# A change to a kernel

A Trainium2 kernel in Tile. Each change is traced through the code before it is run; then its result is given, and at the end why.

## The inputs

The reference program's inputs, by name, type and shape:

~~~text
x: float32 [12500, 128]
src: int32 [212500]
dst: int32 [212500]
edge_weight: float32 [212500]
L0_gnn_W1: float32 [128, 128]
L0_gnn_att_src1: float32 [4, 32]
L0_gnn_att_dst1: float32 [4, 32]
L0_gnn_bias1: float32 [128]
L0_gnn_W2: float32 [128, 128]
L0_gnn_att_src2: float32 [4, 32]
L0_gnn_att_dst2: float32 [4, 32]
L0_gnn_bias2: float32 [128]
L1_gnn_Wm: float32 [257, 128]
L1_gnn_bm: float32 [128]
L1_gnn_W1: float32 [256, 128]
L1_gnn_b1: float32 [128]
L1_gnn_W2: float32 [128, 128]
L1_gnn_b2: float32 [128]
~~~

## The kernel

This version passes the check below.

~~~python
from contextlib import ExitStack
import numpy as np
import concourse.bass as bass
import concourse.tile as tile
from concourse import mybir
from concourse._compat import with_exitstack
from concourse.bass import ds
F32 = mybir.dt.float32
I32 = mybir.dt.int32
BF = mybir.dt.bfloat16
AF = mybir.ActivationFunctionType
ALU = mybir.AluOpType
PSUM = bass.MemoryType.PSUM
DRAM = bass.MemoryType.DRAM
P = 128
N = 12500
E = 212500
H = 4
C = 32
T = 16
S = T * P
Q = 2024
NW = -(-E // Q)
NT = -(-N // P) + 1
NPAD = NT * P
FRONT = P
NCH = -(-E // S)
EPAD = -(-(FRONT + NCH * S + S + 2 * T) // P) * P
TAIL = 20000
BIG = 1.0e30
ROW = P + 2 * H
GROUPS = [1, 2, 4, 4, 4, 15, 15, 15, 15, 15, 15]
EARLY = 4
CHUNK = 6
ASIDE = {-1: [3, 2, 2, 2], 0: [2, 1, 1, 1, 1, 1, 1, 1, 1], 1: [1] * 16}
GAT = [0, 1, 0, 1, 0, 1, -1, -1, 0, 1, -1, 0, 1, 1, -1, 1]
GAT_TAIL = {-1: [0, 1, 0, 1, 0, 1, 0, 1, 0], 0: [1, 1, 2, 2, 2, 1, 1, 1, 1, 1]}
SAGE = [1, 0, 1, 0, 0, 1, 0, 0, -1, 0, -1, 0]
@with_exitstack
def body(ctx, tc, xT, xpad, src, dst, ew, W1, W1T, att, bias1, W2, W2T, bias2, Wm, bm, Wu, b1, Wo, b2, out):
    nc = tc.nc
    assert sum(GROUPS) == NW
    cst = ctx.enter_context(tc.tile_pool(name="cst", bufs=1))
    res = ctx.enter_context(tc.tile_pool(name="res", bufs=1))
    gp = ctx.enter_context(tc.tile_pool(name="gp", bufs=4))
    b2p = ctx.enter_context(tc.tile_pool(name="b2p", bufs=2))
    b6p = ctx.enter_context(tc.tile_pool(name="b6p", bufs=6))
    xp = ctx.enter_context(tc.tile_pool(name="xp", bufs=5))
    sp = ctx.enter_context(tc.tile_pool(name="sp", bufs=3))
    dp = ctx.enter_context(tc.tile_pool(name="dp", bufs=1, space=DRAM))
    ps = ctx.enter_context(tc.tile_pool(name="ps", bufs=2, space=PSUM))
    ps1 = ctx.enter_context(tc.tile_pool(name="ps1", bufs=1, space=PSUM))
    tab1 = dp.tile([NPAD, ROW], F32, name="tab1")
    tab2 = dp.tile([NPAD, ROW], F32, name="tab2")
    ytab = dp.tile([NPAD, P], F32, name="ytab")
    zctab = dp.tile([NPAD, 2 * P], F32, name="zctab")
    nc.scalar.preload_act_table_set("natural_log_exp_and_others")
    later = []
    def around(ap, off, n):
        return bass.AP(tensor=ap.tensor, offset=ap.offset + off, ap=[[T, P], [1, n]])
    def wtile(name, ap, shape, now=False):
        t = cst.tile(shape, F32, name=name)
        if now:
            nc.scalar.dma_start(t, ap)
        else:
            later.append((t, ap))
        return t
    def brow(name, ap):
        return wtile(name, bass.AP(tensor=ap.tensor, offset=ap.offset, ap=[[0, P], [1, P]]), [P, P])
    srcs = res.tile([P, NW, T], I32, name="srcs")
    nc.sync.dma_start(srcs[:, 0, :], around(src, FRONT, T))
    look = cst.tile([NW, 2, P + 1], I32, name="look")
    nc.sync.dma_start(look, bass.AP(tensor=dst.tensor, offset=dst.offset + FRONT - P,
                                    ap=[[Q, NW], [Q, 2], [1, P + 1]]))
    w1t = wtile("w1t", W1T, [P, P], True)
    attc = wtile("attc", att, [P, 4], True)
    w1e = cst.tile([P, ROW], F32, name="w1e")
    nc.scalar.dma_start(w1e[:, :P], W1)
    iota1 = cst.tile([P, P], F32, name="iota1")
    nc.gpsimd.iota(iota1, pattern=[[1, P]], base=1, channel_multiplier=0,
                   allow_small_or_imprecise_dtypes=True)
    pcol = cst.tile([P, 1], F32, name="pcol")
    nc.gpsimd.iota(pcol, pattern=[[0, 1]], base=1, channel_multiplier=1,
                   allow_small_or_imprecise_dtypes=True)
    qcol = cst.tile([P, 1], F32, name="qcol")
    nc.gpsimd.iota(qcol, pattern=[[0, 1]], base=0, channel_multiplier=Q,
                   allow_small_or_imprecise_dtypes=True)
    bmask = cst.tile([P, H], F32, name="bmask")
    nc.vector.memset(bmask, 0.0)
    for h in range(H):
        nc.vector.memset(bmask[h * C:(h + 1) * C, h:h + 1], 1.0)
    ident = cst.tile([P, P], F32, name="ident")
    nc.vector.tensor_scalar(ident, iota1, pcol, None, op0=ALU.is_equal)
    identb = cst.tile([P, P], BF, name="identb")
    nc.vector.tensor_copy(identb, ident)
    ones = cst.tile([P, P], F32, name="ones")
    nc.vector.memset(ones, 1.0)
    eps = cst.tile([P, 1], F32, name="eps")
    nc.vector.memset(eps, 1e-5)
    masks = cst.tile([P, 2], I32, name="masks")
    nc.vector.memset(masks[:, 0:1], -(1 << 8))
    nc.vector.memset(masks[:, 1:2], -(1 << 16))
    csm = []
    csl = []
    for i in range(2):
        t = cst.tile([H, P + 1], F32, name=f"csm{i}")
        nc.vector.memset(t[:, 0:1], -BIG)
        csm.append(t)
        t = cst.tile([P, P + 1], F32, name=f"csl{i}")
        nc.vector.memset(t[:, 0:1], -BIG)
        csl.append(t)
    def attention_columns(wt, we, k):
        amat = cst.tile([P, 2, H], F32, name=f"amat{k}")
        for i in range(2):
            nc.vector.tensor_scalar(amat[:, i, :], bmask, attc[:, k + i:k + i + 1], None, op0=ALU.mult)
        pa = ps1.tile([P, 512], F32, name="pa", tag="fin")
        nc.tensor.matmul(pa[:, :2 * H], wt, amat.rearrange("p a h -> p (a h)"), start=True, stop=True)
        nc.vector.tensor_copy(we[:, P:], pa[:, :2 * H])
    attention_columns(w1t, w1e, 0)
    nz = cst.tile([NW, 1], F32, name="nz")
    nc.vector.tensor_scalar(nz, pcol[:NW], 1.0, None, op0=ALU.is_gt)
    nwf = cst.tile([NW, 2], F32, name="nwf")
    nc.vector.tensor_tensor(nwf[:, 0:1], look[:, 0, P:], nz, op=ALU.mult)
    same = cst.tile([NW, 2, P], F32, name="same")
    nc.vector.tensor_tensor(same, look[:, :, :P], look[:, :, P:].to_broadcast([NW, 2, P]), op=ALU.is_equal)
    delta = cst.tile([NW, 2], F32, name="delta")
    nc.vector.tensor_reduce(delta, same, axis=mybir.AxisListType.X, op=ALU.add)
    wreg = cst.tile([NW, 2], I32, name="wreg")
    nc.vector.tensor_copy(wreg[:, 0:1], nwf[:, 0:1])
    nc.vector.tensor_tensor(wreg[:, 1:2], qcol[:NW], delta[:, 0:1], op=ALU.subtract)
    nwm1 = cst.tile([NW, 1], F32, name="nwm1")
    nc.vector.tensor_scalar(nwm1, nwf[:, 0:1], -1.0, None, op0=ALU.add)
    pnb = ps1.tile([P, 512], F32, name="pnb", tag="acc")
    nc.tensor.matmul(pnb[:, :NW], nwm1.to_broadcast([NW, P]), ident[:NW, :NW], start=True, stop=True)
    nbc = cst.tile([P, NW], F32, name="nbc")
    nc.vector.tensor_copy(nbc, pnb[:, :NW])
    flags = cst.tile([P, 3 + len(GROUPS)], F32, name="flags")
    nc.vector.memset(flags, 0.0)
    nc.vector.tensor_scalar(nwf[:, 1:2], look[:, 1, P:], float(N), None, op0=ALU.min)
    nc.vector.tensor_tensor(flags[:NW, 0:1], nwf[:, 1:2], nwf[:, 0:1], op=ALU.subtract)
    nc.vector.tensor_scalar(flags[:NW, 0:1], flags[:NW, 0:1], float(P), None, op0=ALU.is_gt)
    nc.vector.tensor_tensor(flags[:NW, 1:2], delta[:, 0:1], delta[:, 1:2], op=ALU.subtract)
    nc.vector.tensor_scalar(flags[:NW, 1:2], flags[:NW, 1:2], float(S - Q), None, op0=ALU.is_gt)
    nc.vector.tensor_scalar(flags[:NW, 2:3], delta[:, 0:1], float(P - 1), None, op0=ALU.is_gt)
    def reg(w, i, lo, hi, after):
        if w == 0:
            return 0
        with ExitStack() as st:
            if after is not None:
                st.enter_context(tc.issue_after(after.ins))
            return nc.sync.value_load(wreg[w:w + 1, i:i + 1], min_val=lo, max_val=hi)
    stored = []
    fetched = []
    def node_reg(w):
        return reg(w, 0, 0, N - 1, stored[-2] if len(stored) > 1 else None)
    def base_reg(w):
        return reg(w, 1, w * Q - P, w * Q, fetched[-3] if len(fetched) > 2 else None)
    class Window:
        pass
    every = {n: res.tile([P, NW, T], F32, name=n) for n in ("dl1", "dle", "neg", "isend", "leadn")}
    every["dlc"] = res.tile([P, NW], F32, name="dlc")
    every["u"] = res.tile([P, NW], F32, name="u")
    def edges(o, d, k, last=None):
        cur, prv, nxt = d[:, :, 1:T + 1], d[:, :, 0:T], d[:, :, 2:T + 2]
        shp = [P, k, T]
        nc.vector.tensor_tensor(o["isend"], cur, nxt, op=ALU.not_equal)
        if last is not None:
            nc.vector.tensor_tensor(o["isend"][:, 0, T - 1:], o["isend"][:, 0, T - 1:], last, op=ALU.max)
        nc.vector.tensor_tensor(o["neg"], cur, prv, op=ALU.is_equal)
        nc.vector.tensor_scalar(o["neg"], o["neg"], -1.0, BIG, op0=ALU.add, op1=ALU.mult)
        nc.vector.memset(o["neg"][:, :, 0:1], -BIG)
        lead = b2p.tile([P, max(GROUPS), T], F32, name="lead")[:, :k]
        nc.vector.tensor_tensor(lead, cur, d[:, :, 0:1].to_broadcast(shp), op=ALU.is_equal)
        nc.vector.tensor_scalar(o["leadn"], lead, -1.0, BIG, op0=ALU.add, op1=ALU.mult)
        u = o["u"]
        nc.vector.scalar_tensor_tensor(u, o["isend"][:, :, T - 1], -1.0, lead[:, :, T - 1],
                                       op0=ALU.add, op1=ALU.mult)
        nc.vector.scalar_tensor_tensor(u, u, 1.0, lead[:, :, 0], op0=ALU.add, op1=ALU.mult)
    def labels(o, d, k, before):
        nc.vector.tensor_tensor(o["dl1"], d[:, :, 1:T + 1], before[:, :, None].to_broadcast([P, k, T]),
                                op=ALU.subtract)
        nc.vector.tensor_tensor(o["dle"], o["dl1"], o["isend"], op=ALU.mult)
        nc.vector.tensor_tensor(o["dlc"], o["u"], o["dl1"][:, :, 0], op=ALU.mult)
    starts = [(gi, sum(GROUPS[:gi]), k) for gi, k in enumerate(GROUPS)]
    waiting = []
    def load_edges(gi, w0, k):
        d18 = b2p.tile([P, max(GROUPS), T + 2], I32, name="d18")
        for w in range(w0, w0 + k):
            r = FRONT + base_reg(w)
            if w:
                nc.sync.dma_start(srcs[:, w, :], around(src, r, T))
            fetched.append(nc.sync.dma_start(d18[:, w - w0, :], around(dst, r - 1, T + 2)))
        waiting.append((gi, w0, k, d18))
    def make_ready():
        gi, w0, k, d18 = waiting.pop(0)
        d = d18[:, :k]
        ws = slice(w0, w0 + k)
        o = {n: a[:, ws] for n, a in every.items()}
        edges(o, d, k)
        labels(o, d, k, nbc[:, ws])
        fall = b2p.tile([P, max(GROUPS), T], F32, name="fall")[:, :k]
        nc.vector.tensor_tensor(fall, d[:, :, 0:T], d[:, :, 1:T + 1], op=ALU.is_gt)
        nc.vector.tensor_reduce(flags[:, 3 + gi:4 + gi], fall, axis=mybir.AxisListType.XY, op=ALU.add)
    def more(w):
        if waiting:
            make_ready()
        for s in starts[2:]:
            if starts[s[0] - 1][1] == w:
                load_edges(*s)
    def window(w):
        o = Window()
        o.w = w
        o.src = srcs[:, w]
        o.dl1, o.dle, o.neg, o.isend, o.leadn = (every[n][:, w] for n in ("dl1", "dle", "neg", "isend", "leadn"))
        o.dlc = every["dlc"][:, w:w + 1]
        return o
    def own(layer, w, table):
        nr = node_reg(w)
        hn = b6p.tile([P, ROW], F32, name="hn")
        nc.sync.dma_start(hn, table[ds(nr, P), :])
        xn = None
        if layer == 2:
            xn = b6p.tile([P, P], F32, name="xn")
            nc.sync.dma_start(xn, xpad[ds(nr, P), :])
        return nr, hn, xn
    load_edges(*starts[0])
    hns = cst.tile([P, EARLY, ROW], F32, name="hns")
    first = []
    def load_own(w):
        nr = node_reg(w)
        nc.sync.dma_start(hns[:, w, :P], xpad[ds(nr, P), :])
        first.append((nr, hns[:, w], None))
    load_own(0)
    load_edges(*starts[1])
    for w in range(1, EARLY):
        load_own(w)
    make_ready()
    make_ready()
    chunks = [slice(k, min(k + CHUNK, NT)) for k in range(0, NT, CHUNK)]
    xcs = []
    def load_x(queue):
        c = chunks[len(xcs)]
        xc = xp.tile([P, CHUNK * P], F32, name="xc")
        queue.dma_start(xc[:, :(c.stop - c.start) * P], xT[:, c.start * P:c.stop * P])
        xcs.append(xc)
    for _ in range(5):
        load_x(nc.scalar)
    def table1():
        for ci, c in enumerate(chunks):
            n = c.stop - c.start
            st = sp.tile([P, CHUNK, ROW], F32, name="st")
            for k0 in range(0, n, 3):
                pt = ps.tile([P, 512], F32, name="pt", tag=("rt", "pe")[k0 // 3 % 2])
                for k in range(3):
                    nc.tensor.matmul(pt[:, k * ROW:(k + 1) * ROW], xcs[ci][:, (k0 + k) * P:(k0 + k + 1) * P], w1e,
                                     start=True, stop=True)
                to = st[:, k0:k0 + 3].rearrange("p k r -> p (k r)")
                if k0:
                    nc.vector.tensor_copy(to, pt[:, :3 * ROW])
                else:
                    nc.scalar.activation(to, pt[:, :3 * ROW], AF.Copy)
                if k0 + 3 == n:
                    kept = nc.sync.dma_start(tab1[c.start * P:c.stop * P, :].rearrange("(k p) r -> p k r", p=P), st[:, :n])
                    if len(xcs) < len(chunks):
                        load_x(nc.sync)
                if ci == 8 and not k0:
                    attention_columns(w2t, w2e, 2)
                yield
        with tc.issue_after(kept.ins):
            for a in later:
                nc.sync.dma_start(*a)
    w2t = wtile("w2t", W2T, [P, P], True)
    w2e = cst.tile([P, ROW], F32, name="w2e")
    nc.scalar.dma_start(w2e[:, :P], W2)
    bias1c = wtile("bias1c", bias1.rearrange("(p o) -> p o", o=1), [P, 1], True)
    bias2b = brow("bias2b", bias2)
    bmr = wtile("bmr", bm.rearrange("(o p) -> o p", o=1), [1, P])
    b2r = wtile("b2r", b2.rearrange("(o p) -> o p", o=1), [1, P])
    wwb = brow("wwb", Wm[2 * P:2 * P + 1, :])
    wsd = wtile("wsd", Wm[0:2 * P, :].rearrange("(k p) f -> p k f", p=P), [P, 2, P])
    wu = wtile("wu", Wu.rearrange("(k p) f -> p k f", p=P), [P, 2, P])
    wo = wtile("wo", Wo, [P, P])
    b1c = wtile("b1c", b1.rearrange("(p o) -> p o", o=1), [P, 1])
    zrow = b2p.tile([P, 2 * P], F32, name="zrow", tag="zc")
    nc.vector.memset(zrow, 0.0)
    for k in range(2):
        rows = slice(NPAD - (k + 1) * P, NPAD - k * P)
        later += [(tab2[rows, :], zrow[:, :ROW]), (ytab[rows, :], zrow[:, :P]), (zctab[rows, :], zrow)]
    def gather(table, win, n):
        g = gp.tile([P, T, ROW], F32, name="g")
        for t in range(T):
            nc.gpsimd.indirect_dma_start(
                out=g[:, t, :n], out_offset=None, in_=table,
                in_offset=bass.IndirectOffsetOnAxis(ap=win.src[:, t:t + 1], axis=0))
        return g
    def split(x7, n):
        v = x7.rearrange("p s h t -> p s (h t)") if len(x7.shape) > 3 else x7
        vi = v.bitcast(I32)
        nc.vector.tensor_tensor(vi[:, 1:3], vi[:, 0:1].to_broadcast([P, 2, n]),
                                masks[:, :, None].to_broadcast([P, 2, n]), op=ALU.bitwise_and)
        nc.vector.tensor_tensor(v[:, 3:7:3], v[:, 0:2], v[:, 1:3], op=ALU.subtract)
        return v.bitcast(BF)[:, 0:7:3, 1::2]
    def onehot(r, of, t0, t1):
        k = t1 - t0
        nc.vector.tensor_tensor(r[:, t0:t1], iota1[:, None, :].to_broadcast([P, k, P]),
                                of[:, t0:t1, None].to_broadcast([P, k, P]), op=ALU.is_equal)
    def layernorm(o, r):
        st6 = b2p.tile([P, 6], F32, name="st6")
        nc.vector.bn_stats(st6, r)
        mv = b2p.tile([P, 2], F32, name="mv")
        nc.vector.bn_aggr(mv, st6)
        y = b2p.tile([P, 1], F32, name="y")
        nc.scalar.activation(y, mv[:, 1:2], AF.Ln, bias=eps)
        nc.scalar.activation(y, y, AF.Exp, scale=-0.5)
        v = b2p.tile([P, 1], F32, name="v")
        nc.vector.tensor_scalar(v, mv[:, 1:2], 1e-5, None, op0=ALU.add)
        a = b2p.tile([P, 1], F32, name="nr")
        nc.vector.scalar_tensor_tensor(a, y, y, v, op0=ALU.mult, op1=ALU.mult)
        nc.vector.tensor_scalar(a, a, -0.5, 1.5, op0=ALU.mult, op1=ALU.add)
        nc.vector.tensor_tensor(y, y, a, op=ALU.mult)
        nc.vector.tensor_scalar(o, r, mv[:, 0:1], y, op0=ALU.subtract, op1=ALU.mult)
    def transposed(x, name, func=AF.Copy, **kw):
        pt = ps1.tile([P, 512], F32, name="p" + name, tag="fin")
        nc.tensor.transpose(pt[:, :P], x, ident)
        o = b2p.tile([P, P], F32, name=name)
        nc.scalar.activation(o, pt[:, :P], func, **kw)
        return o
    def self_logits(es, hn):
        z0 = b6p.tile([P, H], F32, name="z0")
        nc.vector.tensor_tensor(z0, hn[:, P:P + H], hn[:, P + H:P + 2 * H], op=ALU.add)
        nc.vector.scalar_tensor_tensor(es, z0, 0.2, z0, op0=ALU.mult, op1=ALU.max)
    def attend(win, g, hn, state=None):
        ax = b6p.tile([P, 7, H], F32, name="ax")
        nc.scalar.activation(ax[:, 0], hn[:, P + H:P + 2 * H], AF.Copy)
        ad3 = split(ax, H)
        if state is None:
            m0 = b6p.tile([P, H], F32, name="es")
            self_logits(m0, hn)
            o0 = hn[:, :P]
        else:
            m0, o0 = state[:, P + H:], state[:, :P]
        yield
        rb = b2p.tile([P, T, P], BF, name="rb")
        rt = b2p.tile([P, T, P], BF, name="rt")
        for q in range(0, T, 8):
            onehot(rb, win.dl1, q, q + 8)
            pt = ps.tile([P, 8, P], BF, name="ptr", tag="rt")
            for t in range(8):
                nc.tensor.transpose(pt[:, t, :], rb[:, q + t, :], identb)
            nc.scalar.activation(rt[:, q:q + 8, :].rearrange("p t e -> p (t e)"),
                                 pt.rearrange("p t e -> p (t e)"), AF.Copy)
            yield
        sm = ps.tile([P, 4, P], F32, name="sm", tag="sm")
        nc.tensor.transpose(sm[:H, 0, :], win.leadn[:, T - 1:].to_broadcast([P, H]), ident)
        p1 = ps.tile([P, T, 3 * H], F32, name="p1", tag="pe")
        for t in range(T):
            nc.tensor.matmul(p1[:, t, :], rt[:, t, :], ad3, start=True, stop=True)
        pas = b2p.tile([H, P], F32, name="pas")
        nc.scalar.activation(pas, sm[:H, 0, :], AF.Copy)
        n64 = b6p.tile([P, H, T], F32, name="n64")
        nc.scalar.activation(n64, win.neg[:, None, :].to_broadcast([P, H, T]), AF.Copy)
        fx = b2p.tile([P, 7, H + 1, T], F32, name="fx")
        nc.scalar.activation(fx[:, 0, H], win.isend, AF.Copy)
        r = b2p.tile([P, T, P], F32, name="r")
        nc.scalar.activation(r.rearrange("p t e -> p (t e)"), rb.rearrange("p t e -> p (t e)"), AF.Copy)
        yield
        z = b2p.tile([P, H, T], F32, name="z")
        nc.vector.tensor_reduce(z.rearrange("p h t -> p t h"), p1.rearrange("p t (k h) -> p t h k", k=3),
                                axis=mybir.AxisListType.X, op=ALU.add)
        nc.vector.tensor_tensor(z, z, g[:, :, P:P + H].rearrange("p t h -> p h t"), op=ALU.add)
        e = b2p.tile([P, H, T], F32, name="e")
        zf, ef = z.rearrange("p h t -> p (h t)"), e.rearrange("p h t -> p (h t)")
        nc.vector.scalar_tensor_tensor(ef, zf, 0.2, zf, op0=ALU.mult, op1=ALU.max)
        f = b2p.tile([P, H, T], F32, name="f")
        nc.vector.tensor_tensor_scan(f.rearrange("p h t -> p (h t)"),
                                     n64.rearrange("p h t -> p (h t)"), ef, -BIG,
                                     op0=ALU.add, op1=ALU.max)
        nc.tensor.transpose(sm[:H, 1, :], f[:, :, T - 1], ident)
        yield
        cs = csm[win.w % 2]
        nc.vector.tensor_tensor_scan(cs[:, 1:], pas, sm[:H, 1, :], -BIG, op0=ALU.add, op1=ALU.max)
        nc.tensor.transpose(sm[:, 2, :H], cs[:, :P], ident[:H, :H])
        yield
        t1 = b2p.tile([P, H, T], F32, name="t1")
        nc.vector.tensor_tensor(t1, sm[:, 2, :H, None].to_broadcast([P, H, T]),
                                win.leadn[:, None, :].to_broadcast([P, H, T]), op=ALU.add)
        nc.vector.tensor_tensor(t1, t1, f, op=ALU.max)
        nc.vector.tensor_tensor(fx[:, 0, :H], t1, win.isend[:, None, :].to_broadcast([P, H, T]), op=ALU.mult)
        f3 = split(fx, (H + 1) * T)
        m3 = sm[:, 3, :3 * (H + 1)]
        for t in range(T):
            nc.tensor.matmul(m3, rb[:, t, :], f3[:, :, t::T], start=(t == 0), stop=(t == T - 1),
                             skip_group_check=True)
        yield
        hb = b6p.tile([P, 1], F32, name="hb")
        nc.vector.tensor_scalar(hb, m3[:, H:H + 1], -1.0, BIG, op0=ALU.add, op1=ALU.mult)
        m = b6p.tile([P, H], F32, name="m")
        nc.vector.tensor_reduce(m, m3.rearrange("p (k h) -> p h k", k=3)[:, :H],
                                axis=mybir.AxisListType.X, op=ALU.add)
        mxs = b6p.tile([P, 7, H], F32, name="mxs")
        mx = mxs[:, 0]
        nc.vector.scalar_tensor_tensor(mx, m, hb, m0, op0=ALU.add, op1=ALU.max)
        mx3 = split(mxs, H)
        p2 = ps.tile([P, T, 3 * H], F32, name="p2", tag="pe")
        for t in range(T):
            nc.tensor.matmul(p2[:, t, :], rt[:, t, :], mx3, start=True, stop=True)
        yield
        p2v = b2p.tile([P, H, T], F32, name="p2v")
        nc.vector.tensor_reduce(p2v.rearrange("p h t -> p t h"), p2.rearrange("p t (k h) -> p t h k", k=3),
                                axis=mybir.AxisListType.X, op=ALU.add)
        d = b2p.tile([P, H, T], F32, name="d")
        nc.vector.tensor_tensor(d, e, p2v, op=ALU.min)
        nc.vector.tensor_tensor(d, d, p2v, op=ALU.subtract)
        nc.scalar.activation(g[:, :, P:P + H], d.rearrange("p h t -> p t h"), AF.Exp)
        yield
        gh = g[:, :, :P].rearrange("p t (h c) -> p t h c", h=H)
        acc = ps1.tile([P, 512], F32, name="acc", tag="acc")
        def weigh(t0, t1):
            nc.vector.tensor_tensor(gh[:, t0:t1], gh[:, t0:t1],
                                    g[:, t0:t1, P:P + H, None].to_broadcast([P, t1 - t0, H, C]), op=ALU.mult)
        def add(t0, t1):
            for t in range(t0, t1):
                nc.tensor.matmul(acc[:, :P + H], r[:, t, :], g[:, t, :P + H], start=(t == 0), stop=False,
                                 skip_group_check=True)
        so = b2p.tile([P, P + H], F32, name="so")
        w0 = so[:, P:]
        nc.vector.tensor_tensor(w0, m0, mx, op=ALU.subtract)
        nc.scalar.activation(w0, w0, AF.Exp)
        weigh(0, 4)
        weigh(4, 8)
        add(0, 2)
        yield
        weigh(8, 12)
        weigh(12, T)
        add(2, 6)
        yield
        nc.vector.tensor_tensor(so[:, :P].rearrange("p (h c) -> p h c", h=H),
                                o0.rearrange("p (h c) -> p h c", h=H),
                                w0[:, :, None].to_broadcast([P, H, C]), op=ALU.mult)
        if state is not None:
            nc.vector.tensor_tensor(w0, w0, state[:, P:P + H], op=ALU.mult)
        add(6, 10)
        yield
        add(10, T)
        nc.tensor.matmul(acc[:, :P + H], ident, so, start=False, stop=True, skip_group_check=True)
        yield acc, mx
    def row_of_2(acc, nr):
        o = normalised(acc)
        yield
        ot = transposed(o, "ot", AF.Relu, bias=bias1c)
        yield
        pf = ps1.tile([P, 512], F32, name="pf", tag="fin")
        nc.tensor.matmul(pf[:, :ROW], ot, w2e, start=True, stop=True)
        row = b2p.tile([P, ROW], F32, name="row")
        nc.scalar.activation(row, pf[:, :ROW], AF.Copy)
        stored.append(nc.sync.dma_start(tab2[ds(nr, P), :], row))
        yield
    def row_of_3(acc, nr, xn):
        o = normalised(acc)
        yield
        nc.vector.tensor_tensor(o, o, bias2b, op=ALU.add)
        nc.vector.scalar_tensor_tensor(o, o, 0.0, xn, op0=ALU.max, op1=ALU.add)
        zc = b2p.tile([P, 3, P], F32, name="zc")
        layernorm(zc[:, 0, :], o)
        yield
        zt = transposed(zc[:, 0, :], "zt")
        pf = ps1.tile([P, 512], F32, name="pf", tag="fin")
        nc.tensor.matmul(pf[:, :2 * P], zt, wsd.rearrange("p k f -> p (k f)"), start=True, stop=False,
                         skip_group_check=True)
        nc.tensor.matmul(pf[:, :P], ones[:1], bmr, start=False, stop=True, skip_group_check=True)
        nc.scalar.activation(zc[:, 1:].rearrange("p k f -> p (k f)"), pf[:, :2 * P], AF.Copy)
        nc.sync.dma_start(ytab[ds(nr, P), :], zc[:, 2, :])
        stored.append(nc.sync.dma_start(zctab[ds(nr, P), :], zc[:, :2].rearrange("p k f -> p (k f)")))
        yield
    def normalised(acc):
        den = b6p.tile([P, H], F32, name="den")
        nc.vector.tensor_scalar(den, acc[:, P:P + H], 1e-16, None, op0=ALU.add)
        nc.vector.reciprocal(den, den)
        o = b2p.tile([P, P], F32, name="o")
        nc.vector.tensor_tensor(o.rearrange("p (h c) -> p h c", h=H),
                                acc[:, :P].rearrange("p (h c) -> p h c", h=H),
                                den[:, :, None].to_broadcast([P, H, C]), op=ALU.mult)
        return o
    def message(win, g, t):
        nc.vector.scalar_tensor_tensor(g[:, t, :P], wwb, win.ew[:, t:t + 1], g[:, t, :P],
                                       op0=ALU.mult, op1=ALU.add)
    def running(win, g, t):
        if t + 1 < T:
            message(win, g, t + 1)
        if t:
            nc.vector.scalar_tensor_tensor(g[:, t, :P], g[:, t - 1, :P], win.neg[:, t:t + 1], g[:, t, :P],
                                           op0=ALU.add, op1=ALU.max)
    def largest(win, g, fresh=True):
        nc.scalar.activation(g[:, :, P], ones[:, :T], AF.Copy)
        pm = ps.tile([P, 4, P], F32, name="pm", tag="rt")
        nc.tensor.matmul(pm[:, 0, :], win.leadn[:, T - 1:].to_broadcast([P, P]), ident, start=True, stop=True)
        pas = b2p.tile([P, P], F32, name="pasl")
        nc.scalar.activation(pas, pm[:, 0, :], AF.Copy)
        rc = b2p.tile([P, 1, P], F32, name="rc")
        onehot(rc, win.dlc, 0, 1)
        re = b2p.tile([P, T, P], F32, name="re", tag="r")
        onehot(re, win.dle, 0, 8)
        yield
        onehot(re, win.dle, 8, T)
        yield
        acc = ps1.tile([P, 512], F32, name="acc", tag="acc")
        if fresh:
            message(win, g, 0)
        for t in range(T):
            if fresh:
                running(win, g, t)
            nc.tensor.matmul(acc[:, :P + 1], re[:, t, :], g[:, t, :P + 1], start=(t == 0), stop=(t == T - 1),
                             skip_group_check=True)
            if t % 4 == 3:
                yield
        pc = ps.tile([P, 4, P], F32, name="pc", tag="sm")
        nc.tensor.transpose(pc[:, 0, :], g[:, T - 1, :P], ident)
        yield
        cs = csl[win.w % 2]
        nc.vector.tensor_tensor_scan(cs[:, 1:], pas, pc[:, 0, :], -BIG, op0=ALU.add, op1=ALU.max)
        nc.tensor.transpose(pc[:, 1, :], cs[:, :P], ident)
        yield
        ci = b2p.tile([P, P + 1], F32, name="ci")
        nc.scalar.activation(ci[:, P:], ones[:, :1], AF.Copy)
        nc.scalar.activation(ci[:, :P], pc[:, 1, :], AF.Copy)
        nc.tensor.matmul(pc[:, 2:4, :].rearrange("p k f -> p (k f)")[:, :P + 1], rc[:, 0, :], ci,
                         start=True, stop=True)
        a = b2p.tile([P, P + 1], F32, name="a")
        nc.scalar.activation(a, acc[:, :P + 1], AF.Copy)
        yield
        hb = b6p.tile([P, 1], F32, name="hbl")
        nc.vector.tensor_scalar(hb, pc[:, 3, 0:1], -1.0, BIG, op0=ALU.add, op1=ALU.mult)
        nc.vector.scalar_tensor_tensor(a[:, :P], pc[:, 2, :], hb, a[:, :P], op0=ALU.add, op1=ALU.max)
        yield a
    def row_of_out(a, zc, nr):
        nc.vector.scalar_tensor_tensor(a[:, :P], zc[:, 1, :], a[:, P:], a[:, :P], op0=ALU.mult, op1=ALU.add)
        zt = transposed(zc[:, 0, :], "ztl")
        at = transposed(a[:, :P], "at")
        yield
        ph = ps1.tile([P, 512], F32, name="ph", tag="fin")
        nc.tensor.matmul(ph[:, :P], wu[:, 0, :], zt, start=True, stop=False)
        nc.tensor.matmul(ph[:, :P], wu[:, 1, :], at, start=False, stop=True)
        ht = b2p.tile([P, P], F32, name="ht")
        nc.scalar.activation(ht, ph[:, :P], AF.Relu, bias=b1c)
        po = ps1.tile([P, 512], F32, name="po", tag="fin")
        nc.tensor.matmul(po[:, :P], ones[:1], b2r, start=True, stop=False)
        nc.tensor.matmul(po[:, :P], ident, zc[:, 0, :], start=False, stop=False)
        nc.tensor.matmul(po[:, :P], ht, wo, start=False, stop=True)
        yield
        rr = b2p.tile([P, P], F32, name="rr")
        layernorm(rr, po[:, :P])
        stored.append(nc.sync.dma_start(out[ds(nr, P), :], rr))
        yield
    def run(order, tail, fetch, stages, before=lambda w: None, aside=()):
        got, live, n = {}, {}, dict.fromkeys(ASIDE, 0)
        for i in range(-3, NW + 2):
            if i + 3 < NW:
                got[i + 3] = fetch(i + 3)
            for lag in tail.get(i - NW, order):
                w = i - lag
                if 0 <= w < NW:
                    if w not in live:
                        before(w)
                        live[w] = stages(w, got.pop(w))
                    next(live[w], None)
                    if i in ASIDE and aside:
                        for _ in range(ASIDE[i][n[i]] if n[i] < len(ASIDE[i]) else 0):
                            next(aside, None)
                        n[i] += 1
        for gen in live.values():
            assert next(gen, live) is live
    def own_z(w):
        nr = node_reg(w)
        et = b6p.tile([P, T], F32, name="et")
        fetched.append(nc.sync.dma_start(et, around(ew, FRONT + base_reg(w), T)))
        zc = b6p.tile([P, 2, P], F32, name="zcl")
        nc.sync.dma_start(zc.rearrange("p k f -> p (k f)"), zctab[ds(nr, P), :])
        return nr, zc, et
    def to_h(x, k):
        def turned(k0):
            m = min(3, k - k0)
            px = ps.tile([P, 512], F32, name="px", tag="rt")
            for i in range(m):
                nc.tensor.transpose(px[:, i * P:(i + 1) * P], x[:, k0 + i, :P], ident)
            xt = b2p.tile([P, 3 * P], F32, name="xt")[:, :m * P]
            nc.scalar.activation(xt, px[:, :m * P], AF.Copy)
            return xt
        nxt = turned(0)
        for k0 in range(0, k, 3):
            m = min(3, k - k0)
            xt, nxt = nxt, turned(k0 + 3) if k0 + 3 < k else None
            ph = ps.tile([P, 512], F32, name="phx", tag="pe")
            for i in range(m):
                nc.tensor.matmul(ph[:, i * ROW:(i + 1) * ROW], xt[:, i * P:(i + 1) * P], w1e,
                                 start=True, stop=True)
            nc.vector.tensor_copy(x[:, k0:k0 + m, :], ph[:, :m * ROW].rearrange("p (k r) -> p k r", r=ROW))
    def gat(layer, w, table, mine):
        nr, hn, xn = mine
        win = window(w)
        early = layer == 1 and w < EARLY
        g = gather(xpad, win, P) if early else gather(table, win, ROW)
        if early and w == 1:
            to_h(hns[:, 1:], EARLY - 1)
        for i, step in enumerate(attend(win, g, hn)):
            if step is None:
                yield
            if early and i == 2:
                to_h(g, T)
        acc, _ = step
        yield
        yield from row_of_2(acc, nr) if layer == 1 else row_of_3(acc, nr, xn)
    def sage(w, mine):
        nr, zc, et = mine
        win = window(w)
        win.ew = et
        for step in largest(win, gather(ytab, win, P)):
            if step is None:
                yield
        yield from row_of_out(step, zc, nr)
    with tc.manual_schedule(engines={mybir.EngineType.DVE, mybir.EngineType.PE, mybir.EngineType.Activation}):
        aside = table1()
        for _ in range(3):
            next(aside)
        to_h(hns[:, :1], 1)
        run(GAT, GAT_TAIL, lambda w: first[w] if w < EARLY else own(1, w, tab1), lambda w, mine: gat(1, w, tab1, mine), more, aside)
        run(GAT, GAT_TAIL, lambda w: own(2, w, tab2), lambda w, mine: gat(2, w, tab2, mine))
        run(SAGE, {}, own_z, sage)
    bad = cst.tile([P, 2], F32, name="bad")
    nc.vector.tensor_reduce(bad[:, 0:1], flags, axis=mybir.AxisListType.X, op=ALU.add)
    pb = ps1.tile([P, 512], F32, name="pb", tag="fin")
    nc.tensor.matmul(pb[:, :1], ones, bad[:, 0:1], start=True, stop=True)
    nc.vector.tensor_scalar(bad[:, 1:2].bitcast(I32), pb[:, :1], 1.0, None, op0=ALU.min)
    esrc = dp.tile([EPAD, 1], I32, name="esrc")
    edst = dp.tile([EPAD, 1], I32, name="edst")
    eew = dp.tile([EPAD, 1], F32, name="eew")
    count = dp.tile([NPAD, 1], F32, name="count")
    rank = dp.tile([EPAD, 1], F32, name="rank")
    states = [dp.tile([NPAD, P + 2 * H], F32, name=f"state{i}") for i in (1, 2)]
    states.append(dp.tile([NPAD, P + 1], F32, name="state3"))
    def column(name, ap, dtype):
        t = b2p.tile([P, 1], dtype, name=name)
        nc.sync.dma_start(t, ap.rearrange("(p o) -> p o", o=1) if len(ap.shape) == 1 else ap)
        return t
    def take(name, table, k):
        t = b2p.tile([P, 1], F32, name=name)
        nc.gpsimd.indirect_dma_start(out=t, out_offset=None, in_=table,
                                     in_offset=bass.IndirectOffsetOnAxis(ap=k, axis=0))
        return t
    def put(table, k, t):
        nc.gpsimd.indirect_dma_start(out=table, out_offset=bass.IndirectOffsetOnAxis(ap=k, axis=0),
                                     in_=t, in_offset=None)
    def sort():
        for to, of in ((edst, dst), (esrc, src), (eew, ew)):
            nc.sync.dma_start(to.rearrange("(p k) o -> p (k o)", p=P), of.rearrange("(p k) -> p k", p=P))
        rows = count.rearrange("(k p) o -> k (p o)", p=P)
        n = b2p.tile([P, P], F32, name="n", tag="o")
        nc.vector.memset(n, 0.0)
        nc.sync.dma_start(rows, n[:NT])
        with tc.For_i(FRONT, FRONT + NCH * S, P) as i:
            d = column("d1", dst[ds(i, P)], I32)
            k = b2p.tile([P, 1], I32, name="k1")
            nc.vector.tensor_scalar(k, d, float(NPAD - 1), None, op0=ALU.min)
            kf = b2p.tile([P, 1], F32, name="kf")
            nc.vector.tensor_copy(kf, k)
            before = take("before", count, k)
            pk = ps1.tile([P, 512], F32, name="pk", tag="fin")
            nc.tensor.matmul(pk[:, :P], kf.to_broadcast([P, P]), ident, start=True, stop=True)
            eq = b2p.tile([P, 2, P], F32, name="eq", tag="zc")
            nc.vector.tensor_scalar(eq[:, 0, :], pk[:, :P], kf, None, op0=ALU.is_equal)
            nc.vector.scalar_tensor_tensor(eq[:, 1, :], iota1, pcol, eq[:, 0, :], op0=ALU.is_lt, op1=ALU.mult)
            more = b2p.tile([P, 2], F32, name="more")
            nc.vector.tensor_reduce(more, eq, axis=mybir.AxisListType.X, op=ALU.add)
            nc.vector.tensor_tensor(more, more, before.to_broadcast([P, 2]), op=ALU.add)
            put(count, k, more[:, 0:1])
            nc.sync.dma_start(rank[ds(i, P), :], more[:, 1:2])
        c = b2p.tile([P, P], F32, name="c", tag="o")
        nc.sync.dma_start(c[:NT], rows)
        upto = b2p.tile([P, P], F32, name="upto", tag="ot")
        nc.vector.tensor_tensor_scan(upto[:NT], ones[:NT], c[:NT], 0.0, op0=ALU.mult, op1=ALU.add)
        nc.vector.tensor_tensor(c[:NT], upto[:NT], c[:NT], op=ALU.subtract)
        later = b2p.tile([P, P], F32, name="later", tag="zt")
        nc.vector.tensor_scalar(later, iota1, pcol, None, op0=ALU.is_gt)
        pk = ps1.tile([P, 512], F32, name="pk", tag="fin")
        nc.tensor.matmul(pk[:NT, :1], later[:NT, :NT], upto[:NT, P - 1:], start=True, stop=True)
        nc.vector.tensor_scalar(c[:NT], c[:NT], pk[:NT, :1], float(FRONT), op0=ALU.add, op1=ALU.add)
        nc.sync.dma_start(rows, c[:NT])
        with tc.For_i(FRONT, FRONT + NCH * S, P) as i:
            d = column("d1", dst[ds(i, P)], I32)
            s = column("s1", src[ds(i, P)], I32)
            e = column("e1", ew[ds(i, P)], F32)
            k = b2p.tile([P, 1], I32, name="k1")
            nc.vector.tensor_scalar(k, d, float(NPAD - 1), None, op0=ALU.min)
            first = take("before", count, k)
            of = column("of", rank[ds(i, P), :], F32)
            to = b2p.tile([P, 1], I32, name="to")
            nc.vector.tensor_tensor(to, first, of, op=ALU.add)
            put(edst, to, d)
            put(esrc, to, s)
            put(eew, to, e)
    def chunks(table, width, once, each):
        with tc.For_i(0, NCH, 1) as c:
            r = FRONT + c * S
            d18 = b2p.tile([P, max(GROUPS), T + 2], I32, name="d18")
            nc.sync.dma_start(d18[:, 0, :], around(edst, r - 1, T + 2))
            nc.sync.dma_start(srcs[:, 0, :], around(esrc, r, T))
            et = b6p.tile([P, T], F32, name="et")
            nc.sync.dma_start(et, around(eew, r, T))
            lohi = b2p.tile([P, 2], I32, name="lohi")
            nc.sync.dma_start(lohi, bass.AP(tensor=edst.tensor, offset=edst.offset + r - 1,
                                            ap=[[0, P], [S, 2]]))
            nc.vector.tensor_scalar(lohi, lohi, 0.0, float(NPAD - 1), op0=ALU.max, op1=ALU.min)
            nc.vector.tensor_scalar(lohi, lohi, 7, None, op0=ALU.arith_shift_right)
            nc.vector.tensor_scalar(nbc[:, 0:1], lohi[:, 0:1], float(P), -1.0, op0=ALU.mult, op1=ALU.add)
            nc.vector.tensor_scalar(lohi[:, 1:2], lohi[:, 1:2], 1.0, None, op0=ALU.add)
            o = {n: a[:, 0:1] for n, a in every.items()}
            edges(o, d18[:, :1], 1, ident[:, P - 1:])
            win = window(0)
            win.ew = et
            g = gather(table, win, width)
            once(win, g)
            b0 = nc.values_load(lohi[0:1, 0:1], min_val=0, max_val=NT - 1)
            b1 = nc.values_load(lohi[0:1, 1:2], min_val=1, max_val=NT)
            with tc.For_i(b0, b1, 1) as b:
                labels(o, d18[:, :1], 1, nbc[:, 0:1])
                nc.vector.tensor_scalar(nbc[:, 0:1], nbc[:, 0:1], float(P), None, op0=ALU.add)
                each(win, g, b * P)
    def rows_at(name, ap, nr, width):
        t = b6p.tile([P, width], F32, name=name)
        nc.sync.dma_start(t, ap[ds(nr, P), :])
        return t
    def gat_general(layer):
        table, keep = (tab1, tab2)[layer - 1], states[layer - 1]
        with tc.For_i(0, NPAD, P) as nr:
            hn = rows_at("hn", table, nr, ROW)
            st = b2p.tile([P, P + 2 * H], F32, name="gst")
            nc.vector.tensor_copy(st[:, :P], hn[:, :P])
            nc.vector.memset(st[:, P:P + H], 1.0)
            self_logits(st[:, P + H:], hn)
            nc.sync.dma_start(keep[ds(nr, P), :], st)
        def each(win, g, nr):
            hn = rows_at("hn", table, nr, ROW)
            old = b2p.tile([P, P + 2 * H], F32, name="gst")
            nc.sync.dma_start(old, keep[ds(nr, P), :])
            g2 = gp.tile([P, T, ROW], F32, name="g2", tag="g")
            nc.scalar.activation(g2, g, AF.Copy)
            for step in attend(win, g2, hn, old):
                pass
            acc, mx = step
            new = b2p.tile([P, P + 2 * H], F32, name="gst2")
            nc.vector.tensor_copy(new[:, :P + H], acc[:, :P + H])
            nc.vector.tensor_copy(new[:, P + H:], mx)
            nc.sync.dma_start(keep[ds(nr, P), :], new)
            for _ in (row_of_2(acc, nr) if layer == 1 else
                      row_of_3(acc, nr, rows_at("xn", xpad, nr, P))):
                pass
        chunks(table, ROW, lambda win, g: None, each)
    def sage_general():
        keep = states[2]
        zs = b2p.tile([P, P + 1], F32, name="a")
        nc.vector.memset(zs[:, :P], -BIG)
        nc.vector.memset(zs[:, P:], 0.0)
        with tc.For_i(0, NPAD, P) as nr:
            nc.sync.dma_start(keep[ds(nr, P), :], zs)
        def once(win, g):
            message(win, g, 0)
            for t in range(T):
                running(win, g, t)
        def each(win, g, nr):
            old = b2p.tile([P, P + 1], F32, name="ci")
            nc.sync.dma_start(old, keep[ds(nr, P), :])
            zc = rows_at("zcl", zctab, nr, 2 * P).rearrange("p (k f) -> p k f", f=P)
            for a in largest(win, g, fresh=False):
                pass
            no = b6p.tile([P, 1], F32, name="hb")
            nc.vector.tensor_scalar(no, a[:, P:], -1.0, BIG, op0=ALU.add, op1=ALU.mult)
            nc.vector.scalar_tensor_tensor(old[:, :P], a[:, :P], no, old[:, :P], op0=ALU.add, op1=ALU.max)
            nc.vector.tensor_tensor(old[:, P:], old[:, P:], a[:, P:], op=ALU.max)
            nc.sync.dma_start(keep[ds(nr, P), :], old)
            nc.vector.tensor_scalar(a[:, :P], old[:, :P], old[:, P:], None, op0=ALU.mult)
            nc.vector.tensor_copy(a[:, P:], old[:, P:])
            for _ in row_of_out(a, zc, nr):
                pass
        chunks(ytab, P, once, each)
    with tc.If(nc.values_load(bad[0:1, 1:2].bitcast(I32), min_val=0, max_val=1) > 0):
        sort()
        gat_general(1)
        gat_general(2)
        sage_general()
def kernel(x, src, dst, edge_weight, L0_gnn_W1, L0_gnn_att_src1, L0_gnn_att_dst1, L0_gnn_bias1, L0_gnn_W2,
           L0_gnn_att_src2, L0_gnn_att_dst2, L0_gnn_bias2, L1_gnn_Wm, L1_gnn_bm, L1_gnn_W1, L1_gnn_b1,
           L1_gnn_W2, L1_gnn_b2):
    import concourse.bacc as bacc
    from concourse.bass_utils import run_bass_kernel_spmd
    x, src, dst, edge_weight = (np.asarray(a) for a in (x, src, dst, edge_weight))
    def padded(a, fill_front, fill_tail):
        f = np.full((FRONT,), fill_front, a.dtype)
        t = np.full((EPAD - FRONT - E,), fill_tail, a.dtype)
        return np.concatenate([f, a, t])
    xp = np.concatenate([x, np.zeros((NPAD - N, P), x.dtype)])
    arrays = {
        "xT": np.ascontiguousarray(xp.T),
        "xpad": xp,
        "src": padded(src, 0, 0),
        "dst": padded(dst, -1, TAIL),
        "ew": padded(edge_weight, 0, 0),
        "W1": np.asarray(L0_gnn_W1),
        "W1T": np.ascontiguousarray(np.asarray(L0_gnn_W1).T),
        "att": np.stack([np.asarray(a).reshape(P) for a in
                         (L0_gnn_att_src1, L0_gnn_att_dst1, L0_gnn_att_src2, L0_gnn_att_dst2)], 1),
        "bias1": np.asarray(L0_gnn_bias1),
        "W2": np.asarray(L0_gnn_W2),
        "W2T": np.ascontiguousarray(np.asarray(L0_gnn_W2).T),
        "bias2": np.asarray(L0_gnn_bias2),
        "Wm": np.asarray(L1_gnn_Wm),
        "bm": np.asarray(L1_gnn_bm),
        "Wu": np.asarray(L1_gnn_W1),
        "b1": np.asarray(L1_gnn_b1),
        "Wo": np.asarray(L1_gnn_W2),
        "b2": np.asarray(L1_gnn_b2),
    }
    nc = bacc.Bacc("TRN2", target_bir_lowering=False, num_devices=1)
    feed, args = {}, {}
    for name, a in arrays.items():
        feed[f"in_{name}_dram"] = a
        args[name] = nc.dram_tensor(f"in_{name}_dram", a.shape, mybir.dt.from_np(a.dtype),
                                    kind="ExternalInput").ap()
    args["out"] = nc.dram_tensor("out_dram", (NPAD, P), F32, kind="ExternalOutput").ap()
    with tile.TileContext(nc) as tc:
        body(tc, **args)
    r = run_bass_kernel_spmd(nc, [feed], core_ids=[0])
    return r.results[0]["out_dram"][:N]
~~~

## The check

Each version is built for the chip and then run in the instruction-level simulator with its race detector on. The run must end, and the outputs must be finite and agree with the reference within bounds. A version can fail by a data race, a semaphore race, a deadlock, NaN or inf, wrong values, a read of memory that it has not written, or a refusal by the build. The simulator fills memory that was never written with NaN and refuses most reads of bytes that still belong to an earlier tile. Tile gives a tile its slot at its first write; tiles of one tag take their slots in the order in which the code first writes them, while other ready work may be reordered; a deadlock over slots is found when the kernel is built.

## Change 1, to the kernel above

~~~diff
--- before.py
+++ after.py
@@ -32,7 +32,10 @@
 GROUPS = [1, 2, 4, 4, 4, 15, 15, 15, 15, 15, 15]
 EARLY = 4
 CHUNK = 6
-ASIDE = {-1: [3, 2, 2, 2], 0: [2, 1, 1, 1, 1, 1, 1, 1, 1], 1: [1] * 16}
+LAG = 1
+FINACC = True
+TAGS = ('fin', 'acc') if FINACC else ('rt', 'pe')
+ASIDE = {-1: [3, 3, 3, 2], 0: [1,1,1,1,1,2,2,2,2], 1:[1]*16}
 GAT = [0, 1, 0, 1, 0, 1, -1, -1, 0, 1, -1, 0, 1, 1, -1, 1]
 GAT_TAIL = {-1: [0, 1, 0, 1, 0, 1, 0, 1, 0], 0: [1, 1, 2, 2, 2, 1, 1, 1, 1, 1]}
 SAGE = [1, 0, 1, 0, 0, 1, 0, 0, -1, 0, -1, 0]
@@ -246,26 +249,35 @@
     for _ in range(5):
         load_x(nc.scalar)
     def table1():
-        for ci, c in enumerate(chunks):
+        def products():
+            for ci, c in enumerate(chunks):
+                st = sp.tile([P, CHUNK, ROW], F32, name="st")
+                for k0 in range(0, c.stop - c.start, 3):
+                    pt = (ps1 if FINACC else ps).tile([P, 512], F32, name="pt", tag=TAGS[k0 // 3 % 2])
+                    for k in range(3):
+                        nc.tensor.matmul(pt[:, k * ROW:(k + 1) * ROW], xcs[ci][:, (k0 + k) * P:(k0 + k + 1) * P],
+                                         w1e, start=True, stop=True)
+                    yield ci, c, k0, st, pt
+        todo = products()
+        ahead = [next(todo) for _ in range(LAG)]
+        while ahead:
+            p = next(todo, None)
+            if p:
+                ahead.append(p)
+            ci, c, k0, st, pt = ahead.pop(0)
             n = c.stop - c.start
-            st = sp.tile([P, CHUNK, ROW], F32, name="st")
-            for k0 in range(0, n, 3):
-                pt = ps.tile([P, 512], F32, name="pt", tag=("rt", "pe")[k0 // 3 % 2])
-                for k in range(3):
-                    nc.tensor.matmul(pt[:, k * ROW:(k + 1) * ROW], xcs[ci][:, (k0 + k) * P:(k0 + k + 1) * P], w1e,
-                                     start=True, stop=True)
-                to = st[:, k0:k0 + 3].rearrange("p k r -> p (k r)")
-                if k0:
-                    nc.vector.tensor_copy(to, pt[:, :3 * ROW])
-                else:
-                    nc.scalar.activation(to, pt[:, :3 * ROW], AF.Copy)
-                if k0 + 3 == n:
-                    kept = nc.sync.dma_start(tab1[c.start * P:c.stop * P, :].rearrange("(k p) r -> p k r", p=P), st[:, :n])
-                    if len(xcs) < len(chunks):
-                        load_x(nc.sync)
-                if ci == 8 and not k0:
-                    attention_columns(w2t, w2e, 2)
-                yield
+            to = st[:, k0:k0 + 3].rearrange("p k r -> p (k r)")
+            if k0:
+                nc.vector.tensor_copy(to, pt[:, :3 * ROW])
+            else:
+                nc.scalar.activation(to, pt[:, :3 * ROW], AF.Copy)
+            if k0 + 3 == n:
+                kept = nc.sync.dma_start(tab1[c.start * P:c.stop * P, :].rearrange("(k p) r -> p k r", p=P), st[:, :n])
+                if len(xcs) < len(chunks):
+                    load_x(nc.sync)
+            if ci == 8 and not k0:
+                attention_columns(w2t, w2e, 2)
+            yield
         with tc.issue_after(kept.ins):
             for a in later:
                 nc.sync.dma_start(*a)
~~~

### Trace

1. Hunks in order.
- Constants: adds `LAG = 1`, `FINACC = True`, `TAGS = ('fin', 'acc')`. `ASIDE` becomes `{-1: [3, 3, 3, 2], 0: [1,1,1,1,1,2,2,2,2], 1:[1]*16}`, so table-1 steps run earlier.
- `table1`: the matmuls move into an inner generator `products()`. Each product's `pt` moves from pool `ps` (tags `rt`/`pe`, two slots each) to `ps1` (tags `fin`/`acc`, one slot each). The copy-out of a product runs one step after its matmuls. `st`, the `tab1` store, `load_x` and `attention_columns` stay with the copy-out.

2. Number of steps. NT = 98 + 1 = 99, so 17 chunks: 16 of six tiles (two products each) and one of three (one product). That gives 33 products. Product #n takes tag `fin` for odd n (k0 = 0) and `acc` for even n (k0 = 3). Call number n of `next(aside)` issues product n+1 and then copies out product n. At call 33, `next(todo, None)` gives None, the last item is popped and `ahead` empties. Call 34 leaves the `while` and issues the `later` loads. `kept` is set by then, and `ahead.pop(0)` never meets an empty list.

3. Does `xcs[ci]` exist one product earlier? Five chunks are loaded up front. Chunk j+5 is loaded at the copy-out that ends chunk j. The first product of chunk 5 (#11) is issued at call 10, when copy-outs 2, 4, 6 and 8 have already brought chunks 5 to 8. The index is valid. The load of chunk j+5 reuses chunk j's slot after all of chunk j's matmuls have been issued, and Tile orders it. This closes.

4. Is `st` safe? Its three slots are taken at the first write, which is the copy-out. Both halves are written before `st[:, :n]` is stored. Shapes are unchanged, and 3·136 = 408 fp32 columns fit a 512-column bank. Copies from PSUM to SBUF by VectorE and ScalarE are legal. This closes.

5. Is the one-slot alternation sound taken alone? Call 1 has #1 in `fin` and issues #2 into `acc`, then copies #1. Call 2 issues #3 into `fin`, whose earlier holder was copied at call 1, then copies #2. So with nothing between, every write finds its slot released. At call 17 (ci = 8, k0 = 0), #18 already sits in `acc` and #17 is copied from `fin`. Then `attention_columns` puts `pa` in `fin` and copies it out before #19 asks for `fin`. This closes too.

6. Who else uses the two tags while `table1` runs? `attend` does `acc = ps1.tile([P, 512], F32, name="acc", tag="acc")`, and `row_of_2` uses `fin` twice. Stages of one window, by the yields:
- 1: setup.
- 2 and 3: one-hots.
- 4: `p1`.
- 5: `z`, `f`.
- 6: `cs`.
- 7: `m3`.
- 8: `p2`.
- 9: exponentials.
- 10: `add(0, 2)`.
- 11: `add(2, 6)`.
- 12: `add(6, 10)`.
- 13: `add(10, T)` and the `ident` matmul.
- 14: `normalised(acc)`.
- 15 and 16: the two `fin` tiles.

So the window's `acc` slot is held from stage 10 until the last read in stage 14.

7. How far is `table1` at each trip? `GAT` has lag 0 five times, lag 1 seven times and lag -1 four times.
- Before `run`: 3 calls.
- i = -3 and -2: no valid w.
- i = -1: only lag -1 gives w = 0, stages 1 to 4, with aside 3+3+3+2 = 11. Total 14.
- i = 0: lag 0 gives w = 0 (stages 5 to 9) and lag -1 gives w = 1 (stages 1 to 4). Nine entries sum to 5 + 8 = 13. Total 27.

In these trips no window stage touches `fin` or `acc`; `to_h`, `ptr`, `p1`, `sm` and `p2` use `ps`. After call 27, #28 waits in `acc`, not yet copied.

8. Trip i = 1, with order `[0, 1, 0, 1, ...]`.
- First entry: w = 1, stage 5. It uses no `ps1` tag. Aside call 28: #29 goes into `fin`, and #28 is copied by `nc.vector.tensor_copy`. That frees `acc`.
- Second entry: lag 1, so w = 0, stage 10. Its `acc` takes the `acc` slot; `add(0, 2)` issues two matmuls.
- Aside call 29: `next(todo, None)` issues #30, which is even and therefore in `acc`. Its `nc.tensor.matmul(pt[...])` is a first write to a tag with one slot, and window 0's `acc` holds that slot.
- Third entry: w = 1, stage 6. Fourth entry: w = 0, stage 11, where `add(2, 6)` comes.

9. Can #30 be granted the slot? The slot frees only after every accessor of window 0's `acc`, among them `add(2, 6)`, `add(6, 10)`, `add(10, T)`, the `ident` matmul with `stop=True`, and the reads in `normalised`. All of these are written later than #30. Those matmuls are TensorE instructions, and the whole `run` lies within `tc.manual_schedule(engines={... PE ...})`, whose name and engine list mean that the written order is kept on TensorE. The implementation of that call is not printed. On that order, #30 waits for the release, the release waits for `add(2, 6)`, and `add(2, 6)` stands behind #30 on the same engine. The cycle is closed. The Trainium skill's page on PSUM also has TensorE matmuls starting and completing in program order, so the chip would not lift them past #30.

10. Could the counts move #30 away? It would need call 29 to come before stage 10 of w = 0, or after the last read in its stage 14. Only 27 calls precede i = 1 and one more precedes the second entry, so 28 is exact. #32 would meet the same held slot at call 31, after the fourth entry. With the former `ps` tags, `acc` was not shared with `table1`, so the interleaving at i = 1 asked nothing of that slot.

11. Could something else fail earlier? `own(1, 4, tab1)` is fetched at the start of i = 1. Copy-outs 1 to 27 have by then put 13 whole chunks, rows 0 to 9983, into stores already issued. The rows near node 480 that window 4 would typically need are among them. No new operand is illegal, and PSUM use does not grow because the tags already exist.

12. Weighing. The lag, the `xcs` index and the `st` slots hold. The fault is the one-slot tag `acc`: product #30 is placed between `add(0, 2)` and `add(2, 6)` of window 0, under a fixed TensorE order. It does not depend on data or timing, and a deadlock over slots is found when the kernel is built. The forecast is a deadlock at the build. The only doubt is whether the manual schedule would let TensorE work overtake #30.

Verdict before the run: it deadlocks (chance of passing: 4 in 100).

### Result

The version deadlocked.

~~~text
DeadlockException: Deadlock detected!
Tile pt_979 (needed by I-980, InstMatmult from kernel.py::258) is waiting for a slot of tag 'acc' of pool 'ps1' (bufs=1); all of that tag's slots are held by acc_971.
If the tiles on a line above must be live at the same time, raise bufs= for their tag or give some of them another tag.
  line 840, in kernel: with tile.TileContext(nc) as tc:
~~~

## Trying a fix

Steps 8 and 9 found it: pt_979 is product #30, issued at call 29, and acc_971 is window 0's `acc`, which holds the single slot of tag 'acc' in pool 'ps1'. #32 would meet it too. The calls must move ahead of stage 10.

~~~diff
--- before.py
+++ after.py
@@ -36,5 +36,5 @@
 FINACC = True
 TAGS = ('fin', 'acc') if FINACC else ('rt', 'pe')
-ASIDE = {-1: [3, 3, 3, 2], 0: [1,1,1,1,1,2,2,2,2], 1:[1]*16}
+ASIDE = {-1: [3, 3, 3, 2], 0: [2] * 9, 1: [1] * 16}
 GAT = [0, 1, 0, 1, 0, 1, -1, -1, 0, 1, -1, 0, 1, 1, -1, 1]
 GAT_TAIL = {-1: [0, 1, 0, 1, 0, 1, 0, 1, 0], 0: [1, 1, 2, 2, 2, 1, 1, 1, 1, 1]}
~~~

Trip 0 now makes 18 calls, so 3 + 11 + 18 = 32 precede trip 1. Call 33, after window 1's stage 5, copies #33, the last product. Window 0 first writes `acc` after that, and its `fin` tiles come later still. `load_x` stays ahead: chunk j+5 arrives at call 2j+2 and is needed at call 2j+10. The remaining risk is another slot wait in the denser trip 0, which seems small. Chance of passing: 90 in 100.

The patched version passed the check.

The run confirms that 32 calls before trip 1 and call 33 before stage 10 of window 0 leave the build free of the deadlock; it was not run on a chip. The patch cures the fault and keeps the lag and the `ps1` tags, but gives up most of the overlap of table steps with trip 1. "The calls must move ahead of stage 10" is too strong: late products could take other tags.

## Why change 1 failed

The rule: under a fixed engine order, a first write to a one-slot tag may not stand between the holder's first write and its last accessor on that engine, nor ahead of other work there for which an accessor on another engine waits. It comes from slot release, which waits for every accessor, and from the order that the name and engine list of `manual_schedule` suggest; its implementation is not printed. Before the change `pt` used `ps` tags `rt` and `pe`, so `table1` asked nothing of window 0's slot.

On a chip. The build stops while the instructions are being ordered, so no program exists and nothing reaches a chip.

The trace in hindsight. Step 1 is loose on `st`: the call `st = sp.tile(...)` moves into `products()`, and only the writes to `st` stay with the copy-out. Steps 7 to 9 decided it. Recounted, their 27 calls before i = 1 and stage 10 before call 29 hold, as do step 2's 33 products and 34 calls. Step 9 rested on `manual_schedule`, whose implementation is not printed; both runs agree with its reading, though the message names no engine order and so does not by itself settle the doubt left in step 12. Step 11's remark about rows near node 480 rested on a guess about the data, which the failing build does not test. The patched version passed with the lag, the `ps1` tags and the `st` slots kept, in line with steps 3 to 5.

To carry over. When interleaved work is moved onto a one-slot tag under a fixed engine order, count each generator's steps and check that, on its engine, no new first write of the tag stands ahead of an accessor of the tile that holds the slot, or ahead of work for which such an accessor waits.
